# A change to a kernel

A Trainium2 kernel in raw Bass. Each change is traced through the code before it is run; then its result is given, and at the end why.

## The inputs

From the reference program:

~~~python
kernel_name = 'mk_gps_d1_gnn_r32_1caf4e'
~~~

The reference program's inputs, by name, type and shape:

~~~text
x: float32 [3125, 256]
src: int32 [50000]
dst: int32 [50000]
edge_attr_128: float32 [50000, 128]
L0_gnn_W_edge: float32 [128, 256]
L0_gnn_b_edge: float32 [256]
L0_gnn_W1: float32 [256, 256]
L0_gnn_b1: float32 [256]
L0_gnn_W2: float32 [256, 256]
L0_gnn_b2: float32 [256]
L0_gnn_eps: float32 []
L0_gnn_gamma: float32 [256]
L0_gnn_beta: float32 [256]
L0_mix_Wq: float32 [256, 256]
L0_mix_Wkv: float32 [512, 256]
L0_mix_Wproj: float32 [256, 256]
L0_mix_bproj: float32 [256]
L0_ffn_Wr: float32 [256, 8]
L0_ffn_br: float32 [8]
L0_ffn_ln_g: float32 [8, 256]
L0_ffn_ln_b: float32 [8, 256]
L0_ffn_W1: float32 [8, 256, 1024]
L0_ffn_b1: float32 [8, 1024]
L0_ffn_W2: float32 [8, 1024, 256]
L0_ffn_b2: float32 [8, 256]
~~~

## The kernel

This version passes the check below. Parts that the changes do not touch are left out, as marked.

~~~python
import concourse.bass as bass
from concourse import mybir
from contextlib import ExitStack
F32 = mybir.dt.float32
F32R = mybir.dt.float32r
I32 = mybir.dt.int32
ALU = mybir.AluOpType
ACT = mybir.ActivationFunctionType
AX = mybir.AxisListType
PE = mybir.EngineType.PE
DVE = mybir.EngineType.DVE
ACT_ENGINE = mybir.EngineType.Activation
POOL = mybir.EngineType.Pool
P = 128
NODES, DIM = 3125, 256
EDGES, EDGE_DIM = 50000, 128
EXPERTS, HIDDEN = 8, 1024
HEAD_DIM = 32
HALVES = DIM // P
TILE = 125
TILES = NODES // TILE
CHUNK_TILES = 5
CHUNKS = TILES // CHUNK_TILES
GT = 6
GROUP = GT * P
GROUPS = -(-EDGES // GROUP)
# ... lines 27 to 42 left out
W_COLS = HALVES * HIDDEN + HIDDEN // P * DIM
W_PIECE = 512
RAWS = 3
STORE_LAG = 6
# ... lines 47 to 57 stand in the diff
assert TAIL <= P and GROUPS % 2 == 0 and SLOTS <= LIST and YS == TOKS and MAIN % TOKS == 0 and MAIN % 2 == 0 and CHUNKS % 2 == 1 and 2 * (TILES + COL_CHUNKS) + 2 == GROUPS == SPLITS + 2
class Chain:
    def __init__(self, eng, sem, base=0):
        self.eng, self.sem, self.base, self.n = eng, sem, base, 0
# ... lines 62 to 65 left out
def build(nc, a, out):
    with ExitStack() as ctx:
        def sb(name, shape, dt=F32):
            return ctx.enter_context(nc.sbuf_tensor(name, shape, dt))
        def sem(name):
            return ctx.enter_context(nc.semaphore(name))
        node_table = nc.dram_tensor("node_table", [NODES, DIM], F32).ap()
# ... lines 73 to 79 left out
        xs = sb("xs", [P, TILES, DIM])
        work_offset = next_offset()
        work = sb("work", [P, 9216])
        wts_offset = next_offset()
        wts = sb("wts", [P, 10752])
        def view(t, lo, *dims):
            n = 1
            for d in dims:
                n *= d
            v = t[:, lo:lo + n]
            if len(dims) == 2:
                v = v.rearrange("p (a b) -> p a b", b=dims[1])
            if len(dims) == 3:
                v = v.rearrange("p (a b c) -> p a b c", b=dims[1], c=dims[2])
            return v
        ea = view(work, 0, 2, GT, EDGE_DIM)
        xg_work = view(work, 1536, 2, GT, DIM)
# ... lines 97 to 103 stand in the diff
        ob = view(work, 6400, 2, 2 * CHUNK_TILES, P)
        oa = view(work, 0, 2, 2 * CHUNK_TILES, P)
        rt = view(work, 0, 6, TILES, EXPERTS)
        oh = work[:, 5120:5120 + 4 * CHUNK_TILES * LIST].rearrange("p (u s t c) -> p u s t c", u=2, s=2, t=CHUNK_TILES)
        tok = view(work, 0, TOKS, DIM)
        xeT = view(work, 1024, 2, HALVES, P)
        hid = view(work, 1536, 2, HIDDEN)
        ys = view(work, 3584, YS, DIM)
        raw = [wts[:, u * W_PIECE:(u + 1) * W_PIECE] for u in range(RAWS)]
# ... lines 113 to 116 left out
        bias = view(wts, 5376, 2, HIDDEN + DIM)
# ... lines 118 to 130 left out
        rel = early[0:GROUPS, 1536:1536 + GROUP]
        src_i = early[0:GROUPS, 2304:2304 + GROUP].bitcast(I32)
        src_f = early[0:GROUPS, 3072:3072 + GROUP]
# ... lines 134 to 136 left out
        relT = sb("relT", [P, GROUPS, GT])
        srcT = sb("srcT", [P, GROUPS, GT], I32)
        idx_cur = sb("idx_cur", [P, GT], I32)
        base_row = sb("base_row", [1, P], I32)
        miss_i = sb("miss_i", [1, 1], I32)
        gstat = sb("gstat", [GROUPS, 4])
        w_edge = sb("w_edge", [P, DIM])
        eaT = sb("eaT", [P, 2, GT, P])
        w1 = sb("w1", [P, HALVES, DIM])
        w2_offset = next_offset()
        w2 = sb("w2", [P, HALVES, DIM])
# ... lines 148 to 151 left out
        wqT = sb("wqT", [P, HALVES, DIM])
        wkvT = sb("wkvT", [P, HALVES, 2 * DIM])
        wpT = sb("wpT", [P, HALVES, DIM])
# ... lines 155 to 160 left out
        b_edge = sb("b_edge", [P, DIM])
        cvec = sb("cvec", [P, 5, HALVES])
        B1, B2, GAMMA, BETA, BPROJ = range(5)
        eps1 = sb("eps1", [P, 1])
# ... lines 165 to 171 left out
        ident = sb("ident", [P, P])
# ... lines 173 to 175 left out
        st = sb("st", [P, TILES, 6])
        ln = sb("ln", [P, 8, TILES])
# ... lines 178 to 207 left out
        bank = [banks[:, i * 512:(i + 1) * 512] for i in range(8)]
        pair01 = banks[:, 0:2 * 512].rearrange("p (b c) -> p b c", b=2)
        eaT_out = pair01[:, :, 0:3 * P]
# ... lines 211 to 216 stand in the diff
        wc_sum = sem("wc_sum")
        wc_ready = sem("wc_ready")
        xw_done = sem("xw_done")
# ... lines 220 to 224 left out
        miss_known = sem("miss_known")
        small_in = sem("small_in")
        ids_in = sem("ids_in")
        pool_chain = sem("pool_chain")
# ... lines 229 to 240 stand in the diff
        tables_ready = sem("tables_ready")
        wT_ready = sem("wT_ready")
        wT_copied = sem("wT_copied")
# ... lines 244 to 252 left out
        onehot_ready = sem("onehot_ready")
# ... lines 254 to 298 left out
        x1_stored = [sem(f"x1_stored{c}") for c in range(CHUNKS)]
# ... lines 300 to 349 left out
        def node_rows(dram, sbuf, c):
            d = dram[c * CHUNK_TILES * TILE:(c + 1) * CHUNK_TILES * TILE, :].rearrange("(p t) d -> p (t d)", p=TILE)
            sbuf = sbuf.rearrange("p t d -> p (t d)")
            return [(d[0:DMA_ROWS], sbuf[0:DMA_ROWS]), (d[DMA_ROWS:TILE], sbuf[DMA_ROWS:TILE])]
        def load_edges(sp, g, n, u, fresh):
            if not fresh:
                sp.wait_ge(eaT_ps, n - 1)
            rows = a["edge_attr_128"][bass.ds(g * GROUP, GROUP), :].rearrange("(p j) d -> p (j d)", j=GT)
            sp.dma_start(ea[:, u].rearrange("p j d -> p (j d)"), rows).then_inc(ea_in[u], 16)
        def load_tail(sp, n, u):
            sp.wait_ge(eaT_ps, n - 1)
            sp.dma_start(ea[0:TAIL, u, 0], a["edge_attr_128"][(GROUPS - 1) * GROUP:EDGES, :]).then_inc(ea_in[u], 16)
# ... lines 362 to 378 left out
        def embed_tail(pe, n, u):
            pe.wait_ge(eaT_ready, n + 1)
            pe.wait_ge(sums_done, PAIRS * n)
            nc.tensor.matmul(bank[2][:, 0:DIM], eaT[:, u, 0], w_edge[:], start=True, stop=True).then_inc(e_ready, PAIRS)
# ... lines 383 to 404 left out
        def copy_window(act, n):
            act.wait_ge(agg_ready, n + 1)
            act.wait_ge(agg_T, n)
            nc.scalar.copy(agg, bank[5][:, 0:DIM]).then_inc(agg_copied, 1)
        def copy_edges(act, n, u, fresh, alone=0):
# ... lines 410 to 412 left out
            nc.scalar.copy(eaT[:, u].rearrange("p (b k) c -> p b (k c)", b=2), eaT_out).then_inc(eaT_ready, 1)
        def copy_tail(act, n, u):
            act.wait_ge(eaT_ps, n + 1)
            act.wait_ge(e_ready, PAIRS * (n - 1))
            nc.scalar.copy(eaT[:, u, 0], eaT_out[:, 0, 0:P]).then_inc(eaT_ready, 1)
# ... lines 418 to 429 left out
        def mark_from_psum(dve, g, u):
            dve.wait_ge(mx_ctx, g // 2)
            nc.vector.tensor_tensor(onehot[:, u], numbers.unsqueeze(1).to_broadcast([P, GT, P]),
                                    relT[:, g].unsqueeze(2).to_broadcast([P, GT, P]), ALU.is_equal).then_inc(onehot_ready, 1)
# ... lines 434 to 436 left out
        def add_tail(dve, n, r, b, u):
            dve.wait_ge(e_ready, PAIRS * (n + 1))
            dve.wait_ge(xg_in[b][0], 32 * r + 16)
            nc.vector.tensor_tensor(msg[:, u, 0], bank[2][:, 0:DIM], xg[b][:, 0], ALU.add).then_inc(sums_done, PAIRS)
        def add_nodes(dve, n, r, b, u):
            for q in range(PAIRS):
                dve.wait_ge(e_ready, PAIRS * n + q + 1)
                dve.wait_ge(xg_in[b][q], 32 * (r + 1))
                nc.vector.tensor_tensor(msg[:, u, 2 * q:2 * q + 2],
                                        bank[2 + q][:].rearrange("p (k c) -> p k c", k=2),
                                        xg[b][:, 2 * q:2 * q + 2], ALU.add).then_inc(sums_done, 1)
        def add_window(dve, n, start, mixed, fresh=False):
# ... lines 449 to 453 left out
            nc.vector.tensor_tensor(w, bank[5][:, DIM:2 * DIM].rearrange("p (h c) -> p h c", h=HALVES),
                                    w, ALU.add).then_inc(agg_read, 1)
# ... lines 456 to 473 left out
        def store_split(sp, i):
            e, lo = i // W_PIECES, i % W_PIECES * W_PIECE
            sp.wait_ge(raw_low, i + 1)
            sp.dma_start(split_table[e, :, lo:lo + W_PIECE], raw_hi[i % RAWS][:].bitcast(F32)).then_inc(split_stored[i % RAWS], 16)
            sp.dma_start(split_table[e, :, W_COLS + lo:W_COLS + lo + W_PIECE], raw_lo[i % RAWS][:].bitcast(F32)).then_inc(split_stored[i % RAWS], 16)
        def round_high(act, i):
# ... lines 480 to 482 left out
            nc.scalar.copy(raw_hi[i % RAWS][:], raw[i % RAWS]).then_inc(raw_high, 1)
        def round_low(dve, i):
# ... lines 485 to 487 left out
            nc.vector.tensor_tensor(raw_lo[i % RAWS][:], raw[i % RAWS], raw_hi[i % RAWS][:].bitcast(F32), ALU.subtract
# ... lines 489 to 491 left out
        def load_biases(sp, e):
            sp.dma_start(bias[:, e % 2, 0:HIDDEN], a["L0_ffn_b1"][e].partition_broadcast(P)).then_inc(bias_in[e % 2], 16)
            sp.dma_start(bias[:, e % 2, HIDDEN:HIDDEN + DIM], a["L0_ffn_b2"][e].partition_broadcast(P)).then_inc(bias_in[e % 2], 16)
        @block.sync
        def _(sp):
            def load_x(c):
                for d, s in node_rows(a["x"], xs[:, c * CHUNK_TILES:(c + 1) * CHUNK_TILES], c):
                    sp.dma_start(s, d).then_inc(x_in[c], 16)
            load_x(0)
            sp.wait_ge(ids_memset, 2)
            for name, t in (("dst", dst_i), ("src", src_i)):
                v = a[name]
# ... lines 504 to 525 stand in the diff
            for t, name in ((ln_g, "L0_ffn_ln_g"), (ln_b, "L0_ffn_ln_b")):
# ... lines 527 to 536 stand in the diff
                load_edges(sp, n, n, n % 2, False)
                with nc.allow_non_contiguous_dma(reason="small columns of constants"):
                    for s, d in loads[2 * (n - 2):2 * (n - 1)]:
# ... lines 540 to 545 left out
                if 0 <= c < CHUNKS:
                    for d, s in node_rows(a["x"], xs[:, c * CHUNK_TILES:(c + 1) * CHUNK_TILES], c):
# ... lines 548 to 553 left out
            sp.wait_ge(miss_known, 1)
# ... lines 555 to 580 left out
            sp.wait_ge(y_sum, CHUNKS - 1)
# ... lines 582 to 586 left out
            def weights_there(e):
                sp.wait_ge(bias_in[e % 2], 32 * (e // 2 + 1))
                sp.wait_ge(w_in[e % 2], 16 * (e // 2 + 1))
                sp.sem_inc(w_ready, 1)
            sp.wait_ge(tk_stored, 32 * CHUNKS)
# ... lines 592 to 609 left out
        def _(pool):
            step = Chain(pool, pool_chain)
            nc.gpsimd.iota(iota_i[:], pattern=[[1, P]], base=0, channel_multiplier=0).then_inc(consts_made, 1)
            nc.gpsimd.iota(part_i[:], pattern=[[1, 1]], base=0, channel_multiplier=1).then_inc(consts_made, 1)
            nc.gpsimd.iota(tokid_i[:].rearrange("p (c k) -> p c k", c=CHUNKS), pattern=[[CHUNK_TILES * TILE, CHUNKS], [1, CHUNK_TILES]], base=0,
                           channel_multiplier=CHUNK_TILES).then_inc(consts_made, 1)
            step(nc.gpsimd.memset(ident[:], 0.0))
            nc.gpsimd.affine_select(out=ident[:], in_=ident[:], compare_op=ALU.not_equal, fill=1.0, base=0,
                                    pattern=[[-1, P]], channel_multiplier=1).then_inc(consts_made, 1)
            nc.gpsimd.memset(ones[:], 1.0).then_inc(consts_made, 1)
            nc.gpsimd.memset(wc_rows[:], 0.0).then_inc(consts_made, 1)
            pool.wait_ge(consts_made, 6)
            nc.gpsimd.tensor_copy(turn_route[:, 0:P], ident[:]).then_inc(consts_made, 1)
            nc.gpsimd.tensor_copy(turn_route[:, P + HALVES * EXPERTS:], ident[:]).then_inc(consts_made, 1)
            step(nc.gpsimd.memset(below[:], 1.0))
            nc.gpsimd.affine_select(out=below[:], in_=below[:], compare_op=ALU.is_gt, fill=0.0, base=0,
                                    pattern=[[1, P]], channel_multiplier=-1).then_inc(consts_made, 1)
            step(nc.gpsimd.memset(blocks[:], 0.0))
            for b in range(P // HEAD_DIM):
                s = slice(b * HEAD_DIM, (b + 1) * HEAD_DIM)
                step(nc.gpsimd.memset(blocks[s, s], 1.0))
# ... lines 631 to 640 stand in the diff
                    pool.wait_ge(sums_done, PAIRS * (n - NB + 1))
                for j in range(tiles):
                    pool.indirect_dma_start(out=xg[n % NB][0:rows, j], out_offset=None, in_=node_table,
                                            in_offset=bass.IndirectOffsetOnAxis(ap=srcT[0:rows, n, j:j + 1], axis=0)
                                            ).then_inc(xg_in[n % NB][j // 2], 16)
            pool.wait_ge(miss_known, 1)
            again = pool.value_load(miss_i[0:1, 0:1], min_val=0, max_val=1)
            with pool.If(again > 0):
                with pool.Fori(0, WINDOWS) as w:
                    with pool.Fori(0, GROUPS) as g:
# ... lines 651 to 654 left out
                        nc.gpsimd.tensor_copy(idx_cur[:], srcT[:, bass.ds(g, 1)].rearrange("p a j -> p (a j)")
                                              ).then_inc(idx_ready, 1)
                        pool.wait_ge(idx_ready, m + 1)
                        pool.sem_inc(pool_passed, 1)
# ... lines 659 to 664 left out
            for c in range(1, CHUNKS):
                pool.wait_ge(y_relu, 2 * c + 2)
                nc.gpsimd.tensor_tensor(y_cur[c], y_cur[c], qT[:, :, c * CHUNK_TILES * TILE:(c + 1) * CHUNK_TILES * TILE],
                                        ALU.add).then_inc(y_sum, 1)
            pool.wait_ge(tk_stored, 32 * CHUNKS)
# ... lines 670 to 672 left out
            def fetch(j, r, u, fresh):
# ... lines 674 to 678 left out
                pool.sem_inc(pool_passed, 1)
# ... lines 680 to 682 left out
            def put(j, u, b, fresh=False):
# ... lines 684 to 688 left out
                pool.sem_inc(pool_passed, 1)
                pool.indirect_dma_start(out=out, out_offset=bass.IndirectOffsetOnAxis(ap=rowc[:, u:u + 1], axis=0),
                                        in_=ys[:, b], in_offset=None, bounds_check=NODES - 1, oob_is_err=False,
                                        compute_op=ALU.add).then_inc(acc_in, 16)
# ... lines 693 to 713 left out
        def _(pe):
            pe.wait_ge(consts_made, 12)
            def keep_busy(b, n):
# ... lines 717 to 728 stand in the diff
                if c == 0:
                    pe.wait_ge(wc_ready, 2)
                pe.wait_ge(xT_copied, 3 * c + 3)
                lo = c * CHUNK_TILES * TILE
                for j, (a0, n) in enumerate(((0, SPLIT), (SPLIT, CHUNK_TILES - SPLIT))):
                    first = XROWS - EXPERTS - (j * CHUNKS + c) * EXPERTS
                    for h in range(HALVES):
                        last = nc.tensor.matmul(bank[7][0:XROWS, 0:n * TILE], wc_rows[:, h, first:first + XROWS],
# ... lines 737 to 776 stand in the diff
                if t == 0:
                    pe.wait_ge(miss_known, 1)
                else:
                    pe.wait_ge(mx_qT, t)
                for k in range(HALVES):
                    last = nc.tensor.matmul(bank[6][0:TILE, :], qT[:, k, t * TILE:(t + 1) * TILE], wkvT[:, k], start=(k == 0), stop=(k == 1))
                last.then_inc(mx_kv, 1)
            def mix_q(t):
                pe.wait_ge(mx_kv_out, 3 * t + 3)
                pe.wait_ge(mx_k, t + 1)
                for o in range(HALVES):
                    for k in range(HALVES):
                        last = nc.tensor.matmul(bank[6][:, o * P:o * P + TILE], wqT[:, k, o * P:(o + 1) * P],
# ... lines 790 to 830 left out
                        last = nc.tensor.matmul(bank[6 + o][:, 0:COLS], attn_w[:, h, o * P:(o + 1) * P], qn[:, h],
                                                start=(h == 0), stop=(h == 1))
                    last.then_inc(ao_ps, 1)
# ... lines 834 to 840 stand in the diff
                if n + 1 < GROUPS:
                    transpose_group(n + 1)
                if n < GROUPS - 1:
                    embed_edges(pe, n, n % 2, n == 0)
                else:
                    embed_tail(pe, n, n % 2)
# ... lines 847 to 852 stand in the diff
                    aggregate(pe, n - 1, (n - 1) % 2, n == 1)
                if n < 2 * TILES:
                    if n % 2 == 0:
# ... lines 856 to 869 left out
            with pe.If(again > 0):
# ... lines 871 to 873 left out
                nc.tensor.transpose(bank[4][:, GT * GROUPS:(GT + 1) * GROUPS], rel[:, 0:P], ident[0:GROUPS, 0:GROUPS]).then_inc(pass_T, 1)
# ... lines 875 to 994 left out
            def slot_down(j, e, fresh):
# ... lines 996 to 1001 left out
                for k in range(HIDDEN // P):
                    if k % 4 == 0:
                        pe.wait_ge(hidT_low, 2 * j + k // 4 + 1)
                    lo = HALVES * HIDDEN + k * DIM
# ... lines 1006 to 1039 left out
            second = pe.value_load(more_i[0:1, 0:1], min_val=0, max_val=1)
            with pe.If(second > 0):
                slots(MAIN, SLOTS - MAIN)
            with pe.Else():
# ... lines 1044 to 1062 stand in the diff
                act.wait_ge(xT_ps, c + 1)
# ... lines 1064 to 1085 stand in the diff
                if t >= 1:
                    act.wait_ge(mx_k, t)
                    act.wait_ge(mx_ctx, t)
                nc.scalar.activation(ek[0:TILE], bank[6][0:TILE, 0:DIM], ACT.Exp).then_inc(mx_kv_out, 1)
                nc.scalar.activation(bank[6][0:TILE, 0:DIM], bank[6][0:TILE, 0:DIM], ACT.Relu).then_inc(mx_kv_out, 1)
                nc.scalar.copy(v_t[0:TILE, :, 0:P], bank[6][0:TILE, DIM:2 * DIM].rearrange("p (h c) -> p h c", h=HALVES)
# ... lines 1092 to 1102 left out
            def copy_attn_w():
                act.wait_ge(attn_w_ps, 2)
                nc.scalar.copy(attn_w[:], bank[7][:].rearrange("p (h c) -> p h c", h=2)).then_inc(attn_w_copied, 1)
# ... lines 1106 to 1116 left out
                                         bias=cvec[:, BPROJ, o:o + 1]).then_inc(ao_ready, 1)
            def copy_group(n):
                if n < GROUPS - 1:
# ... lines 1120 to 1131 stand in the diff
                    else:
                        mix_q(n // 2 - 1)
                if n == DEN0:
# ... lines 1135 to 1150 left out
                if n == 4:
                    act.wait_ge(weights_in, WEIGHT_DMAS * 16)
                    nc.scalar.copy(w1_hi[:], w1[:]).then_inc(w12_high, 1)
                if n == 6:
                    nc.scalar.copy(w2_hi[:], w2[:]).then_inc(w12_high, 1)
# ... lines 1156 to 1166 left out
            def high_h(c, u):
# ... lines 1168 to 1171 left out
                nc.scalar.copy(h_hi[:, u], hT[:, :, c * COLS:(c + 1) * COLS]).then_inc(h_high, 1)
# ... lines 1173 to 1195 left out
            nc.scalar.activation(bns[:, 1], bns[:, 0], ACT.Sqrt).then_inc(bn_sd, 1)
# ... lines 1197 to 1202 left out
            nc.scalar.activation(ln[0:TILE, 6:8], ln[0:TILE, 2:4], ACT.Sqrt).then_inc(l2_sd, 1)
# ... lines 1204 to 1228 left out
            act.wait_ge(tk_ready, CHUNKS)
# ... lines 1230 to 1242 left out
            def slot_high(j, u, fresh):
# ... lines 1244 to 1246 left out
                nc.scalar.copy(xeT_hi[:, u], xeT[:, u]).then_inc(xe_hi, 1)
# ... lines 1248 to 1279 left out
        def _(dve):
            step = Chain(dve, dve_chain)
            def moments_to_ln(chain, t, n):
                s = st[0:TILE, bass.ds(t, n)].rearrange("p t s -> p s t")
                L = ln[0:TILE, :, bass.ds(t, n)]
                chain(nc.vector.tensor_tensor(L[:, 0], s[:, 1], s[:, 4], ALU.subtract))
                chain(nc.vector.tensor_tensor(L[:, 1], s[:, 1], s[:, 4], ALU.add))
                chain(nc.vector.tensor_tensor(L[:, 0], L[:, 0], L[:, 0], ALU.mult))
                chain(nc.vector.tensor_tensor(L[:, 2], s[:, 2], s[:, 5], ALU.add))
                chain(nc.vector.scalar_tensor_tensor(out=L[:, 2], in0=L[:, 2], scalar=4.0 / DIM, in1=L[:, 0],
                                                     op0=ALU.mult, op1=ALU.add))
# ... lines 1291 to 1349 stand in the diff
            step(nc.vector.scalar_tensor_tensor(out=span, in0=dst_f, scalar=float(FAR), in1=rel,
                                                op0=ALU.is_lt, op1=ALU.mult))
            nc.vector.tensor_reduce(gstat[:, 1:2], span, AX.X, ALU.max).then_inc(top_ready, 1)
            dve.wait_ge(top_T, 1)
            step(nc.vector.tensor_reduce(gstat[0:1, 3:4], bank[6][0:1, 0:GROUPS], AX.X, ALU.max))
            nc.vector.tensor_scalar(miss_i[:], gstat[0:1, 3:4], float(WINDOW), None, ALU.is_ge).then_inc(miss_known, 1)
            dve.wait_ge(miss_known, 1)
            def mix_h(t):
# ... lines 1358 to 1360 left out
                nc.vector.scalar_tensor_tensor(out=w, in0=qT[:, :, t * TILE:(t + 1) * TILE], scalar=eps1[:], in1=w,
                                               op0=ALU.mult, op1=ALU.add).then_inc(mx_h, 1)
            def h_group(n):
                if n % 2 == 0 and n < 2 * TILES:
                    if n // 2 % CHUNK_TILES == 0:
                        dve.wait_ge(xT_copied, 3 * (n // 2 // CHUNK_TILES + 1))
                    mix_h(n // 2)
            def mix_k(t):
# ... lines 1369 to 1371 left out
                nc.vector.scalar_tensor_tensor(out=k_t[0:TILE], in0=ek[0:TILE], scalar=1.0, in1=bank[6][0:TILE, 0:DIM],
                                               op0=ALU.min, op1=ALU.add).then_inc(mx_k, 1)
            def mix_q(t):
                dve.wait_ge(mx_q_out, 2 * t + 2)
                nc.vector.scalar_tensor_tensor(out=qT[:, :, t * TILE:(t + 1) * TILE], in0=eq[:], scalar=1.0, in1=by_half(bank[6]),
                                               op0=ALU.min, op1=ALU.add).then_inc(mx_qT, 1)
            def mask_context():
                dve.wait_ge(mx_ctx, TILES)
                for h in range(HALVES):
                    c = bank[7][:, h * (P + 2):h * (P + 2) + P + 1]
                    nc.vector.tensor_tensor(ctx_m[:, h], c[:, 0:P], blocks[:], ALU.mult).then_inc(ctx_masked, 1)
# ... lines 1383 to 1389 left out
            def attn_norm(c):
# ... lines 1391 to 1393 left out
                nc.vector.scalar_tensor_tensor(out=qn, in0=dinv[:, c % 2], scalar=1e6,
                                               in1=qT[:, :, c * COLS:(c + 1) * COLS],
                                               op0=ALU.min, op1=ALU.mult).then_inc(qn_ready, 1)
            def windows_from(g):
                return nc.values_load_multi_w_load_instructions(base_row[0:1, g:g + GT], engines=(DVE,), min_val=0,
# ... lines 1399 to 1401 left out
            for n in range(GROUPS):
                if n + 1 < GROUPS:
                    h_group(n + 1)
                last = n == GROUPS - 1
                if n >= 2:
# ... lines 1407 to 1412 stand in the diff
                    mark_window(dve, n, n % 2)
                else:
                    if n == 2:
# ... lines 1416 to 1435 left out
                if n == 5:
                    dve.wait_ge(w12_high, 1)
                    nc.vector.tensor_tensor(w1_lo[:], w1[:], w1_hi[:].bitcast(F32), ALU.subtract).then_inc(w12_low, 1)
                if n == 7:
                    dve.wait_ge(w12_high, 2)
                    nc.vector.tensor_tensor(w2_lo[:], w2[:], w2_hi[:].bitcast(F32), ALU.subtract).then_inc(w12_low, 1)
# ... lines 1442 to 1449 left out
            with dve.If(again > 0):
                nc.vector.tensor_scalar(rel, rel, float(WINDOW), None, ALU.is_ge).then_inc(pass_tables, 1)
                dve.wait_ge(pass_tables, 1)
                nc.vector.scalar_tensor_tensor(out=rel, in0=dst_f, scalar=float(4 * FAR), in1=rel,
                                               op0=ALU.add, op1=ALU.mult).then_inc(pass_tables, 1)
                dve.wait_ge(pass_tables, 2)
                nc.vector.tensor_scalar(rel, rel, float(4 * FAR), None, ALU.subtract).then_inc(pass_tables, 1)
# ... lines 1457 to 1461 left out
                nc.vector.memset(relT[:, GROUPS - 1], -4.0 * FAR).then_inc(pass_tables, 1)
# ... lines 1463 to 1465 left out
                with dve.Fori(0, WINDOWS) as w:
                    dve.wait_ge(pass_done, w + 1)
                    dve.sem_inc(pass_begun, 1)
# ... lines 1469 to 1473 left out
                    nc.vector.tensor_scalar(relT[:], relT[:], float(WINDOW), None, ALU.subtract).then_inc(pass_done, 1)
# ... lines 1475 to 1514 left out
            nc.vector.tensor_scalar(bns[:, 0], mv[:, :, 1], LN_EPS, None, ALU.add).then_inc(bn_step, 1)
# ... lines 1516 to 1519 left out
            nc.vector.tensor_tensor(bns[:, 3], cvec[:, BETA], bns[:, 0], ALU.subtract).then_inc(bn_step, 1)
            dve.wait_ge(x_again, 32 * CHUNKS)
# ... lines 1522 to 1536 left out
            nc.vector.tensor_tensor(y_cur[0], y_cur[0], qT[:, :, 0:CHUNK_TILES * TILE], ALU.add).then_inc(y_first, 1)
            for c in range(CHUNKS):
                for b, m in enumerate((2, 2, 1)):
# ... lines 1540 to 1544 left out
                    nc.vector.tensor_tensor(rows, turned, rows, ALU.add).then_inc(x1_ready, 1)
# ... lines 1546 to 1552 left out
            dve.wait_ge(x1_stats, CHUNKS)
            L = [ln[0:TILE, k] for k in range(8)]
# ... lines 1555 to 1558 left out
            nc.vector.tensor_scalar(L[3], L[3], LN_EPS, None, ALU.add).then_inc(l2_step, 1)
# ... lines 1560 to 1562 left out
            dve.wait_ge(lg_added, 3 * CHUNKS)
# ... lines 1564 to 1566 left out
            nc.vector.scalar_tensor_tensor(out=L[5], in0=L[1], scalar=-0.5, in1=L[4],
                                           op0=ALU.mult, op1=ALU.mult).then_inc(l2_step, 1)
# ... lines 1569 to 1572 left out
            for s, src in ((0, lg), (1, R[:, 3])):
# ... lines 1574 to 1577 left out
                if s == 1:
                    nc.vector.tensor_tensor(S[:, 2], S[:, 1], S[:, 0], ALU.subtract).then_inc(gate_in, 1)
# ... lines 1580 to 1583 left out
            nc.vector.tensor_tensor(R[:, 2], R[:, 0], R[:, 1], ALU.add).then_inc(cnt_ready, 1)
# ... lines 1585 to 1605 left out
            nc.vector.tensor_tensor(S[:, 5], S[:, 3], S[:, 4], ALU.mult).then_inc(gate_ready, 1)
# ... lines 1607 to 1643 left out
            dve.wait_ge(list_step, CHUNKS)
# ... lines 1645 to 1659 left out
            def slot_bias(j, u, e, fresh):
                for c in range(2):
# ... lines 1662 to 1665 left out
                    nc.vector.tensor_tensor(hid[:, u, c * 512:(c + 1) * 512], bank[1 + c][:], b1, ALU.add).then_inc(hid_b, 1)
            def slot_copy(j, fresh):
                for c in range(2):
# ... lines 1669 to 1671 left out
                    nc.vector.tensor_tensor(hidT_lo[:, 4 * c:4 * c + 4], bank[3 + c][:].rearrange("p (k c) -> p k c", k=4),
                                            hidT_hi[:, 4 * c:4 * c + 4].bitcast(F32), ALU.subtract).then_inc(hidT_low, 1)
# ... lines 1674 to 1731 left out
~~~

## The check

Each version is built for the chip and then run in the instruction-level simulator with its race detector on. The run must end, and the outputs must be finite and agree with the reference within bounds. A version can fail by a data race, a semaphore race, a deadlock, NaN or inf, wrong values, a read of memory that it has not written, or a refusal by the build. The simulator fills memory that was never written with NaN and refuses most reads of bytes that still belong to an earlier tile. The race detector takes semaphore waits and drains, with what follows from them, as order. Queue order serves between TensorE's matmuls and transposes, except in the row-tile case below; on another engine it does not order a compute instruction's write after an earlier compute instruction's read, whatever the distance. It also counts as data races, when nothing orders them, two engines on one PSUM bank and 32-partition quadrant, reads included; two matmuls from different row tiles of one tiling mode into one bank and quadrant; and two Pool instructions in which different Q7 cores both read or both write the same 16 partitions, the cores being counted from each operand's start partition. A wait on an engine's compute instruction covers its earlier compute instructions. Most reads of SBUF or PSUM bytes last written under another tensor's name are refused, padding included.

## Change 1, to the kernel above

~~~diff
--- before.py
+++ after.py
@@ -47,11 +47,11 @@
 W_PIECES = W_COLS // W_PIECE
 SPLITS = EXPERTS * W_PIECES
 CONST_DMAS = 10
-WEIGHT_DMAS = 7
+WEIGHT_DMAS = 5
 SPLIT = 3
 XROWS = 2 * CHUNKS * EXPERTS
-STAGES = 4
-LEAD = ((0,), (1, 2), (3, 4))
+ROUNDS = ((0, 1), (1, 2), (2, 3), (3, 5))
+BY_POOL = 3
 FAR = 8192
 LN_EPS = 1e-5
 DMA_ROWS = 112
@@ -97,7 +97,7 @@
         xg = [xg_work[:, 0], xg_work[:, 1]]
         msg = view(work, 4608, 2, GT, DIM)
         onehot = view(work, 7680, 2, GT, P)
-        table_stage = view(work, 1536, STAGES * CHUNK_TILES, DIM).rearrange("p (u t) d -> p u t d", u=STAGES)
+        table_stage = [view(t, o, CHUNK_TILES, DIM) for t, o in ((work, 1536), (work, 2816), (work, 4096), (work, 5376), (wts, 0))]
         w_natural = view(work, 7168, 8, DIM)
         z1 = view(work, 0, 2, HALVES, COLS)
         y_cur = [view(work, o, HALVES, CHUNK_TILES * TILE) for o in (0, 1250, 5120, 6370, 7620)]
@@ -211,6 +211,7 @@
         numbers = bank[7][:, 3 * P:4 * P]
         x_in = [sem(f"x_in{c}") for c in range(CHUNKS)]
         consts_in = sem("consts_in")
+        w_edge_in = sem("w_edge_in")
         weights_in = sem("weights_in")
         xT_ps = sem("xT_ps")
         xT_copied = sem("xT_copied")
@@ -229,12 +230,15 @@
         pool_passed = sem("pool_passed")
         consts_made = sem("consts_made")
         dve_chain = sem("dve_chain")
+        stats_ready = sem("stats_ready")
         var_ready = sem("var_ready")
         sd_ready = sem("sd_ready")
         ln_ready = sem("ln_ready")
         xn_ready = sem("xn_ready")
-        rows_ready = sem("rows_ready")
-        rows_stored = [sem(f"rows_stored{i}") for i in range(STAGES)]
+        xn_last = sem("xn_last")
+        rows_pool = sem("rows_pool")
+        rows_dve = sem("rows_dve")
+        rows_stored = sem("rows_stored")
         ids_memset = sem("ids_memset")
         rel_ready = sem("rel_ready")
         ids_T = sem("ids_T")
@@ -504,22 +508,9 @@
                 full = (GROUPS - 1) * GROUP
                 sp.dma_start(t[0:GROUPS - 1], v[0:full].rearrange("(g e) -> g e", e=GROUP)).then_inc(ids_in, 16)
                 sp.dma_start(t[GROUPS - 1:GROUPS, 0:TAIL], v[full:EDGES].unsqueeze(0)).then_inc(ids_in, 16)
-            load_x(2)
+            load_x(3)
             load_x(4)
-            weights = [
-                (w_natural[:, 0:2], a["L0_mix_Wq"].rearrange("(r p) c -> p r c", p=P)),
-                (w_natural[:, 2:6], a["L0_mix_Wkv"].rearrange("(r p) c -> p r c", p=P)),
-                (w_natural[:, 6:8], a["L0_mix_Wproj"].rearrange("(r p) c -> p r c", p=P)),
-                (w_edge[:], a["L0_gnn_W_edge"]),
-                (w1[:], a["L0_gnn_W1"].rearrange("(k p) c -> p k c", p=P)),
-                (w2[:], a["L0_gnn_W2"].rearrange("(k p) c -> p k c", p=P)),
-                (eps1[:], a["L0_gnn_eps"].partition_broadcast(P)),
-            ]
-            assert len(weights) == WEIGHT_DMAS
-            for s, d in weights:
-                sp.dma_start(s, d).then_inc(weights_in, 16)
             load_edges(sp, 0, 0, 0, True)
-            load_edges(sp, 1, 1, 1, True)
             loads = [(br[:], a["L0_ffn_br"].partition_broadcast(P))]
             for n, name in enumerate(("L0_gnn_b1", "L0_gnn_b2", "L0_gnn_gamma", "L0_gnn_beta", "L0_mix_bproj")):
                 loads.append((cvec[:, n], a[name].rearrange("(h p) -> p h", p=P)))
@@ -527,10 +518,18 @@
                 for h in range(HALVES):
                     loads.append((t[:, :, h], a[name][:, h * P:(h + 1) * P].rearrange("e p -> p e")))
             assert len(loads) == CONST_DMAS
-            for c in range(CHUNKS):
-                sp.wait_ge(rows_ready, c + 1)
-                for d, s in node_rows(node_table, table_stage[:, c % STAGES], c):
-                    sp.dma_start(d, s).then_inc(rows_stored[c % STAGES], 16)
+            for c, ready, n in ((0, rows_pool, 1), (1, rows_pool, 2), (4, rows_dve, 1), (2, rows_pool, 3), (3, rows_dve, 2)):
+                sp.wait_ge(ready, n)
+                for d, s in node_rows(node_table, table_stage[c], c):
+                    sp.dma_start(d, s).then_inc(rows_stored, 16)
+            sp.dma_start(w_edge[:], a["L0_gnn_W_edge"]).then_inc(w_edge_in, 16)
+            sp.dma_start(w_natural[:, 2:6], a["L0_mix_Wkv"].rearrange("(r p) c -> p r c", p=P)).then_inc(weights_in, 16)
+            load_edges(sp, 1, 1, 1, True)
+            sp.dma_start(w_natural[:, 0:2], a["L0_mix_Wq"].rearrange("(r p) c -> p r c", p=P)).then_inc(weights_in, 16)
+            sp.dma_start(w_natural[:, 6:8], a["L0_mix_Wproj"].rearrange("(r p) c -> p r c", p=P)).then_inc(weights_in, 16)
+            sp.dma_start(w1[:], a["L0_gnn_W1"].rearrange("(k p) c -> p k c", p=P)).then_inc(weights_in, 16)
+            sp.dma_start(w2[:], a["L0_gnn_W2"].rearrange("(k p) c -> p k c", p=P)).then_inc(weights_in, 16)
+            sp.wait_ge(rows_stored, 32 * CHUNKS)
             for i in range(RAWS):
                 load_raw(sp, i)
             for n in range(2, GROUPS - 1):
@@ -631,10 +630,35 @@
             nc.gpsimd.memset(tiny[:], 1e-30).then_inc(consts_made, 1)
             nc.gpsimd.memset(qT[:, :, NODES:NODES_PAD], 0.0).then_inc(consts_made, 1)
             nc.gpsimd.memset(v_t[:], 1.0).then_inc(consts_made, 1)
+            def moments(r):
+                lo, hi = ROUNDS[r]
+                pool.wait_ge(stats_ready, r + 1)
+                v = st[0:TILE, lo * CHUNK_TILES:hi * CHUNK_TILES].rearrange("p t s -> p s t")
+                L = ln[0:TILE, :, lo * CHUNK_TILES:hi * CHUNK_TILES]
+                step(nc.gpsimd.tensor_tensor(L[:, 0], v[:, 1], v[:, 4], ALU.subtract))
+                step(nc.gpsimd.tensor_tensor(L[:, 1], v[:, 1], v[:, 4], ALU.add))
+                step(nc.gpsimd.tensor_tensor(L[:, 0], L[:, 0], L[:, 0], ALU.mult))
+                step(nc.gpsimd.tensor_tensor(L[:, 2], v[:, 2], v[:, 5], ALU.add))
+                step(nc.gpsimd.tensor_scalar(L[:, 2], L[:, 2], 1.0 / DIM, LN_EPS, ALU.mult, ALU.add))
+                step(nc.gpsimd.tensor_scalar(L[:, 0], L[:, 0], 0.25, None, ALU.mult))
+                step(nc.gpsimd.tensor_tensor(L[:, 2], L[:, 2], L[:, 0], ALU.add))
+                pool.sem_inc(var_ready, 1)
+            def add_bias(c):
+                if c == 0:
+                    pool.wait_ge(small_in, 48)
+                pool.wait_ge(xn_ready, CHUNK_TILES * (c + 1))
+                nc.gpsimd.tensor_tensor(table_stage[c][0:TILE], xs[0:TILE, c * CHUNK_TILES:(c + 1) * CHUNK_TILES],
+                                        b_edge[0:TILE].unsqueeze(1).to_broadcast([TILE, CHUNK_TILES, DIM]), ALU.add
+                                        ).then_inc(rows_pool, 1)
+            for r in range(3):
+                moments(r)
+            add_bias(0)
+            moments(3)
+            for c in range(1, BY_POOL):
+                add_bias(c)
             nc.gpsimd.memset(hT[:], 0.0).then_inc(h_zero, 1)
-            for u in range(STAGES):
-                pool.wait_ge(rows_stored[u], 32 * len(range(u, CHUNKS, STAGES)))
-            pool.wait_ge(tables_ready, 5)
+            pool.wait_ge(rows_stored, 32 * CHUNKS)
+            pool.wait_ge(tables_ready, 2)
             for n in range(GROUPS):
                 rows, tiles = (P, GT) if n < GROUPS - 1 else (TAIL, 1)
                 if n >= NB:
@@ -717,12 +741,19 @@
                 for i in range(n):
                     nc.tensor.matmul(bank[b][:, 0:P], ones[:], ones[:], start=True, stop=True)
             def x_transpose(c):
-                pe.wait_ge(xn_ready, CHUNK_TILES * (c + 1))
-                pe.wait_ge(xT_copied, 3 * c)
+                if c < CHUNKS - 1:
+                    pe.wait_ge(xn_ready, CHUNK_TILES * (c + 1))
+                else:
+                    pe.wait_ge(xn_last, CHUNK_TILES)
+                if c == 1:
+                    pe.wait_ge(wc_ready, 1)
+                    pe.wait_ge(tables_ready, 2)
+                if c >= 2:
+                    pe.wait_ge(xT_copied, 3 * (c - 1))
                 for k in range(CHUNK_TILES):
                     for h in range(HALVES):
                         o = ((k % 2) * HALVES + h) * TILE
-                        last = nc.tensor.transpose(bank[k // 2][:, o:o + TILE],
+                        last = nc.tensor.transpose(bank[3 * (c % 2) + k // 2][:, o:o + TILE],
                                                    xs[0:TILE, c * CHUNK_TILES + k, h * P:(h + 1) * P], ident[0:TILE, 0:TILE])
                 last.then_inc(xT_ps, 1)
             def x_route(c):
@@ -737,40 +768,46 @@
                                                 qT[:, h, lo + a0 * TILE:lo + (a0 + n) * TILE], start=(c == 0 and j == 0 and h == 0),
                                                 stop=(c == CHUNKS - 1), skip_group_check=True)
                 last.then_inc(xw_done, 1)
-            pe.wait_ge(small_in, 32)
+            pe.wait_ge(small_in, 48)
             for k in range(HALVES):
                 last = nc.tensor.matmul(bank[3][:, 0:EXPERTS], ones[:], wr[:, k], start=(k == 0), stop=(k == 1))
             last.then_inc(wc_sum, 1)
             keep_busy(0, 16)
             pe.wait_ge(rel_ready, 1)
-            nc.tensor.transpose(bank[6][0:1, 0:GROUPS], gstat[:, 0:1], ident[0:GROUPS, 0:GROUPS])
-            for j in range(GT):
-                nc.tensor.transpose(bank[4][:, j * GROUPS:(j + 1) * GROUPS], rel[:, j:GROUP:GT], ident[0:GROUPS, 0:GROUPS])
-            nc.tensor.transpose(bank[4][:, GT * GROUPS:(GT + 1) * GROUPS], rel[:, 0:P], ident[0:GROUPS, 0:GROUPS])
             for j in range(GT):
                 nc.tensor.transpose(bank[5][:, j * GROUPS:(j + 1) * GROUPS], src_f[:, j:GROUP:GT], ident[0:GROUPS, 0:GROUPS])
             nc.tensor.transpose(bank[5][:, GT * GROUPS:(GT + 1) * GROUPS], src_f[:, 0:P], ident[0:GROUPS, 0:GROUPS]).then_inc(ids_T, 1)
             x_transpose(0)
+            x_transpose(1)
             x_route(0)
-            x_transpose(1)
             x_transpose(2)
             x_route(1)
-            pe.wait_ge(weights_in, WEIGHT_DMAS * 16)
-            pe.wait_ge(tables_ready, 5)
-            for rb in range(8):
-                for k in range(HALVES):
-                    if rb < 2:
-                        o = bank[3][:, k * 256 + rb * P:k * 256 + (rb + 1) * P]
-                    elif rb < 6:
-                        o = bank[4 + k][:, (rb - 2) * P:(rb - 1) * P]
-                    else:
-                        o = bank[6][:, k * 256 + (rb - 6) * P:k * 256 + (rb - 5) * P]
-                    last = nc.tensor.transpose(o, w_natural[:, rb, k * P:(k + 1) * P], ident[:])
-            last.then_inc(wT_ready, 1)
             x_transpose(3)
             x_route(2)
             x_transpose(4)
             x_route(3)
+            pe.wait_ge(xT_copied, 3 * (CHUNKS - 1))
+            pe.wait_ge(rel_ready, 2)
+            nc.tensor.transpose(bank[5][0:1, 0:GROUPS], gstat[:, 0:1], ident[0:GROUPS, 0:GROUPS])
+            for j in range(GT):
+                nc.tensor.transpose(bank[6][:, j * GROUPS:(j + 1) * GROUPS], rel[:, j:GROUP:GT], ident[0:GROUPS, 0:GROUPS])
+            nc.tensor.transpose(bank[6][:, GT * GROUPS:(GT + 1) * GROUPS], rel[:, 0:P], ident[0:GROUPS, 0:GROUPS]).then_inc(ids_T, 1)
+            def turn_weights():
+                pe.wait_ge(weights_in, WEIGHT_DMAS * 16)
+                pe.wait_ge(miss_known, 1)
+                for rb in range(2, 6):
+                    for k in range(HALVES):
+                        last = nc.tensor.transpose(bank[5 + k][:, (rb - 2) * P:(rb - 1) * P], w_natural[:, rb, k * P:(k + 1) * P],
+                                                   ident[:])
+                last.then_inc(wT_ready, 1)
+                pe.wait_ge(wT_copied, 2)
+                for rb in range(2):
+                    for i in range(2):
+                        for k in range(HALVES):
+                            last = nc.tensor.transpose(bank[5 + i][:, k * 256 + rb * P:k * 256 + (rb + 1) * P],
+                                                       w_natural[:, 6 * i + rb, k * P:(k + 1) * P], ident[:])
+                last.then_inc(wT_ready, 1)
+                pe.wait_ge(wT_copied, 4)
             def transpose_group(n):
                 transpose_edges(pe, n, n // 2, n % 2, n == 0, GT if n < GROUPS - 1 else 1).then_inc(eaT_ps, 1)
             def mix_kv(t):
@@ -834,7 +871,7 @@
             pe.wait_ge(xT_copied, 3 * CHUNKS)
             transpose_group(0)
             x_route(4)
-            pe.wait_ge(wT_copied, 4)
+            pe.wait_ge(w_edge_in, 16)
             for n in range(GROUPS):
                 if n >= 2:
                     turn_window(pe, n - 2)
@@ -847,6 +884,7 @@
                 if n == 0:
                     pe.wait_ge(top_ready, 1)
                     nc.tensor.transpose(bank[6][0:1, 0:GROUPS], gstat[:, 1:2], ident[0:GROUPS, 0:GROUPS]).then_inc(top_T, 1)
+                    turn_weights()
                 if n == DEN0:
                     attn_weights()
                 if n >= 1:
@@ -1044,19 +1082,21 @@
                 pe.nop()
         @block.scalar
         def _(act):
+            for c in (1, 2):
+                for d, s in node_rows(a["x"], xs[:, c * CHUNK_TILES:(c + 1) * CHUNK_TILES], c):
+                    act.dma_start(s, d).then_inc(x_in[c], 16)
             act.dma_start(b_edge[:], a["L0_gnn_b_edge"].partition_broadcast(P)).then_inc(small_in, 16)
             with nc.allow_non_contiguous_dma(reason="small columns of constants"):
                 act.dma_start(wr[:], a["L0_ffn_Wr"].rearrange("(k p) e -> p k e", p=P)).then_inc(small_in, 16)
-            for c in (1, 3):
-                for d, s in node_rows(a["x"], xs[:, c * CHUNK_TILES:(c + 1) * CHUNK_TILES], c):
-                    act.dma_start(s, d).then_inc(x_in[c], 16)
-            act.wait_ge(consts_made, 12)
-            def normalise_x(r, chunks):
-                lo, hi = chunks[0] * CHUNK_TILES, (chunks[-1] + 1) * CHUNK_TILES
+            act.dma_start(eps1[:], a["L0_gnn_eps"].partition_broadcast(P)).then_inc(small_in, 16)
+            nc.scalar.preload_act_table(ACT.Sqrt)
+            def normalise_x(r):
+                lo, hi = ROUNDS[r]
+                tiles = slice(lo * CHUNK_TILES, hi * CHUNK_TILES)
                 act.wait_ge(var_ready, r + 1)
-                nc.scalar.activation(ln[0:TILE, 3, lo:hi], ln[0:TILE, 2, lo:hi], ACT.Sqrt).then_inc(sd_ready, 1)
+                nc.scalar.activation(ln[0:TILE, 3, tiles], ln[0:TILE, 2, tiles], ACT.Sqrt).then_inc(sd_ready, 1)
                 act.wait_ge(ln_ready, r + 1)
-                for t in range(lo, hi):
+                for t in range(lo * CHUNK_TILES, (lo + 1) * CHUNK_TILES):
                     nc.scalar.activation(xs[0:TILE, t], xs[0:TILE, t], ACT.Identity, bias=ln[0:TILE, 5, t:t + 1],
                                          scale=ln[0:TILE, 4, t:t + 1]).then_inc(xn_ready, 1)
             def copy_xT(c):
@@ -1064,22 +1104,15 @@
                 for b, m in enumerate((2, 2, 1)):
                     t = c * CHUNK_TILES + 2 * b
                     nc.scalar.copy(qT[:, :, t * TILE:(t + m) * TILE].rearrange("p h (m c) -> p h m c", m=m),
-                                   bank[b][:, 0:m * HALVES * TILE].rearrange("p (m h c) -> p h m c", m=m, h=HALVES)
+                                   bank[3 * (c % 2) + b][:, 0:m * HALVES * TILE].rearrange("p (m h c) -> p h m c", m=m, h=HALVES)
                                    ).then_inc(xT_copied, 1)
-            normalise_x(0, LEAD[0])
+            for r in range(3):
+                normalise_x(r)
             copy_xT(0)
-            normalise_x(1, LEAD[1])
-            copy_xT(1)
-            normalise_x(2, LEAD[2])
-            copy_xT(2)
-            act.wait_ge(wT_ready, 1)
-            nc.scalar.copy(wqT[:], bank[3][:].rearrange("p (k c) -> p k c", k=2)).then_inc(wT_copied, 1)
-            for k in range(2):
-                nc.scalar.copy(wkvT[:, k], bank[4 + k][:]).then_inc(wT_copied, 1)
-            nc.scalar.copy(wpT[:], bank[6][:].rearrange("p (k c) -> p k c", k=2)).then_inc(wT_copied, 1)
-            for c in range(3, CHUNKS):
+            normalise_x(3)
+            for c in range(1, CHUNKS):
                 copy_xT(c)
-            act.wait_ge(xn_ready, TILES)
+            act.wait_ge(xn_ready, TILES - CHUNK_TILES)
             nc.scalar.preload_act_table(ACT.Exp)
             def mix_kv(t):
                 act.wait_ge(mx_kv, t + 1)
@@ -1120,12 +1153,21 @@
                     copy_edges(act, n, n % 2, n < 2)
                 else:
                     copy_tail(act, n, n % 2)
+            def copy_weights():
+                act.wait_ge(wT_ready, 1)
+                for k in range(2):
+                    nc.scalar.copy(wkvT[:, k], bank[5 + k][:]).then_inc(wT_copied, 1)
+                act.wait_ge(wT_ready, 2)
+                for t, b in ((wqT, 5), (wpT, 6)):
+                    nc.scalar.copy(t[:], bank[b][:].rearrange("p (k c) -> p k c", k=2)).then_inc(wT_copied, 1)
             copy_group(0)
             act.wait_ge(xw_done, CHUNKS)
             nc.scalar.copy(xw[:], bank[7][0:XROWS, 0:SPLIT * TILE]).then_inc(xw_copied, 1)
             for n in range(GROUPS):
                 if n + 1 < GROUPS:
                     copy_group(n + 1)
+                if n == 0:
+                    copy_weights()
                 if 1 <= n <= 2 * TILES:
                     if n % 2 == 1:
                         mix_kv(n // 2)
@@ -1291,59 +1333,69 @@
                 chain(nc.vector.tensor_scalar(L[:, 2], L[:, 2], 0.25, LN_EPS, ALU.mult, ALU.add))
             nc.vector.memset(dst_i, FAR).then_inc(ids_memset, 1)
             nc.vector.memset(src_i, 0).then_inc(ids_memset, 1)
-            def norm_of_x(r, chunks):
-                lo, n = chunks[0] * CHUNK_TILES, len(chunks) * CHUNK_TILES
-                for c in chunks:
-                    dve.wait_ge(x_in[c], 32)
-                    for t in range(c * CHUNK_TILES, (c + 1) * CHUNK_TILES):
-                        last = nc.vector.bn_stats(st[0:TILE, t], xs[0:TILE, t])
-                step(last)
-                moments_to_ln(step, lo, n)
-                dve.sem_inc(var_ready, 1)
+            def stats_of(c):
+                dve.wait_ge(x_in[c], 32)
+                for t in range(c * CHUNK_TILES, (c + 1) * CHUNK_TILES):
+                    last = nc.vector.bn_stats(st[0:TILE, t], xs[0:TILE, t])
+                return last
+            def scale_of(r):
+                lo, n = ROUNDS[r][0] * CHUNK_TILES, (ROUNDS[r][1] - ROUNDS[r][0]) * CHUNK_TILES
                 dve.wait_ge(sd_ready, r + 1)
                 step(nc.vector.reciprocal(ln[0:TILE, 4, lo:lo + n], ln[0:TILE, 3, lo:lo + n]))
                 nc.vector.scalar_tensor_tensor(out=ln[0:TILE, 5, lo:lo + n], in0=ln[0:TILE, 1, lo:lo + n], scalar=-0.5,
                                                in1=ln[0:TILE, 4, lo:lo + n], op0=ALU.mult, op1=ALU.mult).then_inc(ln_ready, 1)
+            def normalise_x(c):
+                dve.wait_ge(ln_ready, len(ROUNDS))
+                for t in range(c * CHUNK_TILES, (c + 1) * CHUNK_TILES):
+                    nc.vector.tensor_scalar(xs[0:TILE, t], xs[0:TILE, t], ln[0:TILE, 4, t:t + 1], ln[0:TILE, 5, t:t + 1],
+                                            ALU.mult, ALU.add).then_inc(xn_last, 1)
             def add_bias(c):
-                dve.wait_ge(xn_ready, CHUNK_TILES * (c + 1))
-                if c >= STAGES:
-                    dve.wait_ge(rows_stored[c % STAGES], 32)
-                nc.vector.tensor_tensor(table_stage[0:TILE, c % STAGES], xs[0:TILE, c * CHUNK_TILES:(c + 1) * CHUNK_TILES],
+                if c < CHUNKS - 1:
+                    dve.wait_ge(xn_ready, CHUNK_TILES * (c + 1))
+                else:
+                    dve.wait_ge(xn_last, CHUNK_TILES)
+                nc.vector.tensor_tensor(table_stage[c][0:TILE], xs[0:TILE, c * CHUNK_TILES:(c + 1) * CHUNK_TILES],
                                         b_edge[0:TILE].unsqueeze(1).to_broadcast([TILE, CHUNK_TILES, DIM]), ALU.add
-                                        ).then_inc(rows_ready, 1)
-            norm_of_x(0, LEAD[0])
+                                        ).then_inc(rows_dve, 1)
+            stats_of(0).then_inc(stats_ready, 1)
+            scale_of(0)
+            stats_of(1).then_inc(stats_ready, 1)
+            stats_of(2).then_inc(stats_ready, 1)
+            dve.wait_ge(ids_in, 64)
+            nc.vector.tensor_copy(src_f, src_i).then_inc(rel_ready, 1)
+            scale_of(1)
+            stats_of(3)
+            scale_of(2)
+            stats_of(4).then_inc(stats_ready, 1)
+            tail = slice((GT + 1) * GROUPS - 1, (GT + 1) * GROUPS)
+            dve.wait_ge(ids_T, 1)
+            nc.vector.tensor_copy(srcT[:], bank[5][:, 0:GT * GROUPS].rearrange("p (j g) -> p g j", j=GT)
+                                  ).then_inc(tables_ready, 1)
+            dve.wait_ge(tables_ready, 1)
+            nc.vector.tensor_copy(srcT[:, GROUPS - 1, 0:1], bank[5][:, tail]).then_inc(tables_ready, 1)
+            scale_of(3)
+            normalise_x(4)
+            dve.wait_ge(small_in, 48)
+            add_bias(4)
+            add_bias(3)
             dve.wait_ge(wc_sum, 1)
             dve.wait_ge(consts_made, 12)
             nc.vector.scalar_tensor_tensor(out=wc, in0=bank[3][:, 0:EXPERTS].unsqueeze(1).to_broadcast([P, HALVES, EXPERTS]),
                                            scalar=-1.0 / DIM, in1=wr[:], op0=ALU.mult, op1=ALU.add).then_inc(wc_ready, 1)
             dve.wait_ge(wc_ready, 1)
             nc.vector.tensor_copy(wc_rows[:, :, XROWS - EXPERTS:XROWS], wc).then_inc(wc_ready, 1)
-            dve.wait_ge(ids_in, 64)
             step(nc.vector.tensor_copy(dst_f, dst_i))
             step(nc.vector.tensor_reduce(gstat[:, 0:1], dst_f, AX.X, ALU.min))
             step(nc.vector.tensor_scalar(gstat[:, 0:1], gstat[:, 0:1], 0.0, float(NODES - 1), ALU.max, ALU.min))
             step(nc.vector.tensor_scalar(rel, dst_f, gstat[:, 0:1], None, ALU.subtract))
-            step(nc.vector.tensor_copy(src_f, src_i))
             nc.vector.memset(gstat[:, 2:3], 0.0).then_inc(rel_ready, 1)
-            norm_of_x(1, LEAD[1])
-            dve.wait_ge(small_in, 32)
-            add_bias(0)
             step(nc.vector.tensor_copy(iota_f[:], iota_i[:]))
-            dve.wait_ge(ids_T, 1)
-            tail = slice((GT + 1) * GROUPS - 1, (GT + 1) * GROUPS)
-            nc.vector.tensor_copy(srcT[:], bank[5][:, 0:GT * GROUPS].rearrange("p (j g) -> p g j", j=GT)
+            dve.wait_ge(ids_T, 2)
+            nc.vector.tensor_copy(relT[:], bank[6][:, 0:GT * GROUPS].rearrange("p (j g) -> p g j", j=GT)
                                   ).then_inc(tables_ready, 1)
-            nc.vector.tensor_copy(relT[:], bank[4][:, 0:GT * GROUPS].rearrange("p (j g) -> p g j", j=GT)
-                                  ).then_inc(tables_ready, 1)
-            nc.vector.tensor_copy(base_row[:, 0:GROUPS], bank[6][0:1, 0:GROUPS]).then_inc(tables_ready, 1)
-            dve.wait_ge(tables_ready, 3)
-            nc.vector.tensor_copy(srcT[:, GROUPS - 1, 0:1], bank[5][:, tail]).then_inc(tables_ready, 1)
-            nc.vector.tensor_copy(relT[:, GROUPS - 1, 0:1], bank[4][:, tail]).then_inc(tables_ready, 1)
-            norm_of_x(2, LEAD[2])
-            for c in range(1, CHUNKS - 1):
-                add_bias(c)
-            add_bias(CHUNKS - 1)
-            dve.wait_ge(weights_in, WEIGHT_DMAS * 16)
+            nc.vector.tensor_copy(base_row[:, 0:GROUPS], bank[5][0:1, 0:GROUPS]).then_inc(tables_ready, 1)
+            dve.wait_ge(tables_ready, 4)
+            nc.vector.tensor_copy(relT[:, GROUPS - 1, 0:1], bank[6][:, tail]).then_inc(tables_ready, 1)
             step(nc.vector.tensor_scalar(eps1[:], eps1[:], 1.0, None, ALU.add))
             step(nc.vector.tensor_copy(part_f[:], part_i[:]))
             step(nc.vector.tensor_copy(tokid[:], tokid_i[:]))
@@ -1407,6 +1459,8 @@
                     add_window(dve, n - 2, starts[(n - 2) % GT], mixed_by(n + 1), n == 2)
                 if n >= 2:
                     dve.wait_ge(agg_ready, n - 1)
+                if n == 0:
+                    dve.wait_ge(wT_ready, 2)
                 if last:
                     mark_tail(dve, n % 2)
                 elif n < 2 or n > 2 * TILES:
~~~

### Trace

Step 1. Hunks in order.
- Constants: WEIGHT_DMAS becomes 5; ROUNDS and BY_POOL replace STAGES and LEAD.
- `table_stage`: five buffers, work 1536, 2816, 4096, 5376 and wts 0, each 1280 columns.
- Semaphores: w_edge_in, stats_ready, xn_last, rows_pool, rows_dve, one rows_stored.
- SP: x chunks 3 and 4, new store order, weight loads after the stores, a wait for rows_stored.
- Pool: variance, bias for chunks 0 to 2, tables_ready 2.
- PE: x transposes alternate banks 0-2 and 3-5; src ids in bank 5, rel ids in bank 6, minima in bank 5; `turn_weights` moves into n == 0.
- ACT: x chunks 1 and 2, eps1, four rounds, `copy_weights` at n == 0; the consts_made wait goes.
- DVE: split statistics, chunk 4 normalised, chunks 3 and 4 biased, a wT_ready 2 wait at n == 0.

Step 2. Staging space. The work stages end at 5376 + 1280 = 6656; `ea` ends at 1536 and `w_natural` begins at 7168, so neither is touched. Stage 4 covers wts 0..1280, where `raw` occupies 0..1536. SP runs `sp.wait_ge(rows_stored, 32 * CHUNKS)` before `load_raw`. Ten DMAs give exactly 160, and both waiters ask for 160, so no partial count is used. The definition of `early` is left out; its place relative to wts cannot be read from the print.

Step 3. DMA totals. weights_in receives Wkv, Wq, Wproj, w1 and w2: 5 × 16 = 80, which equals the waits. small_in receives b_edge, wr and eps1: 48, and every printed wait is 48. w_edge_in is 16, awaited before `embed_edges`. The `eps1` addition on DVE follows its small_in 48 wait.

Step 4. Can the early handshake cycle?
- DVE runs stats_of(0), then waits for sd_ready 1. Pool moments(0) needs stats_ready 1; ACT's Sqrt needs var_ready 1. Closed.
- scale_of(2) needs moments(2), which needs stats_ready 3, given before scale_of(1).
- DVE then waits for ids_T 1. PE needs small_in 48 and rel_ready 1, the latter from the src_f copy already issued.
- scale_of(3) needs sd_ready 4. ACT reaches it after copy_xT(0), which needs x_transpose(0), which needs xn_ready 5. Pool reaches moments(3) after add_bias(0), which also needs xn_ready 5. Neither needs scale_of(3).
- x_transpose(1) waits for wc_ready 1. DVE gives it after add_bias(3), which needs xn_ready 20; ACT reaches that after copy_xT(0) only, not copy_xT(1). No cycle appears.

Step 5. Variance and in-place writes. Old: ((a+b)·4/256 + d²)·0.25 + eps. New: (a+b)/256 + eps + 0.25·d². They are equal, and each Pool step is passed through `step`; the body of Chain is left out. ROUNDS[3] covers tiles 15..24, while ACT normalises 15..19 only (`(lo + 1) * CHUNK_TILES`) and DVE 20..24. xn_ready therefore ends at 20, as ACT's last wait expects. Does DVE's write of xs chunk 4 race with its own `bn_stats` reads? Queue order would not suffice, but `dve.wait_ge(ln_ready, len(ROUNDS))` is met by DVE's own later instruction, and that wait covers earlier ones. Pool reads st after stats_ready 4, which follows stats_of(3) on the same engine. All Pool operands of the new operations start at partition 0 and lie in SBUF; the Trainium skill's PSUM page bars only PSUM operands there.

Step 6. PSUM banks before the loop.
- Bank 3 holds the wc sum, bank 5 the src ids. x_transpose(1) overwrites 3-5 after wc_ready 1 and tables_ready 2, both following DVE's reads.
- x_transpose(2) uses 0-2 after xT_copied 3; (3) uses 3-5 after 6; (4) uses 0-2 after 9.
- The rel transposes use bank 6, unused until then, and bank 5 after `pe.wait_ge(xT_copied, 3 * (CHUNKS - 1))` = 12, which covers chunk 3's copy out of 5.
- 7 × 66 = 462 columns fit one bank. The `tail` column 461 is the last transpose's.
- relT's tail write waits for tables_ready 4, after the full copy.

Step 7. turn_weights. PE at n = 0 needs top_ready, sent by DVE before its loop, then miss_known 1. DVE reads bank 6 for the maximum before miss_known, and reads banks 5 and 6 for the tables earlier still. Four row blocks × 2 halves fill 5 and 6; ACT copies give wT_copied 2; the second fill writes 5 for Wq and 6 for Wproj, columns k·256 + rb·128, matching `(k c)`. PE waits for 4. mix_kv(0) into bank 6 and aggregate(0) at n = 1 into bank 5 come later in PE order. ACT reaches copy_weights after copy_group(1), whose input transpose_group(1) PE issues before turn_weights, and after xw_done 5, issued before the loop. Some of copy_edges' waits are left out, but the printed e_ready producer, embed_edges(0), also precedes turn_weights.

Step 8. Is w_natural (7168..9216) overwritten while PE still reads it? onehot is 7680..9216 and msg slot 1 is 6144..7680. DVE executes `dve.wait_ge(wT_ready, 2)` before the first mark_window, and the second wT_ready rides on the last transpose. add_nodes for slot 1 comes later. That wait cannot block for ever: nothing in step 7 needs DVE past miss_known.

Step 9. Removed waits. ACT no longer waits for consts_made. Its first writes to qT follow PE's transposes, and PE waits for consts_made 12 first; v_t writes follow mx_kv. DVE writes wc_rows after its own consts_made 12. Pool's weaker tables_ready 2 covers both srcT writes, which is all the gather reads from the tables; node_table is complete at rows_stored 160. DVE's register reads of base_row come after chained steps that cover the copy.

Step 10. The second load of x into xs. Its direct waits are partly unseen, but SP has passed rows_stored 160, hence both add_bias engines' reads, and `load_edges` with eaT_ps, which follows PE's transposes of x.

Step 11. Weighing. No printed line leads to a cycle, an unordered access or a wrong number. The riskiest new access is the late read of w_natural under onehot, closed by `dve.wait_ge(wT_ready, 2)`; next is stage 4 in wts, closed towards raw by the rows_stored wait, with `early` unseen. The forecast is that the version passes, with a data race the likeliest alternative.

Verdict before the run: it passes the check (chance of passing: 80 in 100).

### Result

The version passed the check.

## Why change 1 passed

A near version failed with a data race:

~~~text
RaceCondition: Single-core race (core 0)
WRITE(work) without proper synchronization with prior op READ(work) which is PE instruction #123, but this WRITE is only synchronized with PE instructions through #122.
Prior Instruction I-2710 :  PE Matmult wait:S[miss_known]>=1 out=[dt.float32@banks_set+2560:[[4096, 128], [1, 128]]] in=[dt.float32@ident_set:[[128, 128], [1, 128]], dt.float32@work_set+7680:[[9216, 128], [1, 128]]] start_tensor_calc=True stop_tensor_calc=True is_transpose=True tile_size=(128, 128) tile_position=(0, 0) 
[cut]
~~~

From that version to this one:

~~~diff
--- before.py
+++ after.py
@@ -1460,4 +1460,6 @@
                 if n >= 2:
                     dve.wait_ge(agg_ready, n - 1)
+                if n == 0:
+                    dve.wait_ge(wT_ready, 2)
                 if last:
                     mark_tail(dve, n % 2)
~~~

The passing version depends on the new DVE line `dve.wait_ge(wT_ready, 2)` at n == 0. The kernel before the change turned the weights ahead of the `top_T` transpose. There DVE's `dve.wait_ge(top_T, 1)` covered those earlier PE reads, because by the check's rule a wait on a compute instruction covers that engine's earlier compute instructions. The change puts `turn_weights()` after that transpose, so `top_T` no longer covers them.

The near version lacks only the wait. Its message names a PE transpose with `wait:S[miss_known]>=1`, reading `work_set+7680` into `banks_set+2560`. That is row block 2 of `w_natural` (7168 + 2·256) going to bank 5, the first transpose of `turn_weights`. Instruction #122 is likely the `top_T` transpose. The WRITE's own line is cut; it is likely `mark_window` at n = 0, since `onehot` also starts at 7680.

The value 2 orders the second batch as well: it reads row blocks 6 and 7, columns 8704 to 9216, inside onehot slot 1, and no printed line but this wait orders the n = 1 mark after them. Blocks 0 and 1, columns 7168 to 7680, overlap msg slot 1, but `add_nodes` for group 1 waits for an `e_ready` that PE gives only after `turn_weights`. A wait for 1 was not run. The wait does not deadlock: PE's second batch needs only ACT's first two copies.

On a chip. No chip run of this version is shown, and a pass in the simulator leaves that open.

The trace in hindsight. The forecast was right. Step 8 decided it: it set `w_natural` (7168 to 9216) against `onehot` (7680 to 9216) and closed on the wait that the near version lacks. Recounted: 6656, 80, 48, 160, 462 and column 461 all hold. Step 2 left `early` against stage 4 open, step 10 rested partly on unseen load waits, step 5 on the body of Chain, and step 7 on `copy_edges`' left-out waits. The pass settles these for the paths and inputs of the simulated run only.

To carry over. When reads of an overlaid buffer move behind the instruction whose semaphore used to cover them, recheck every later writer of those bytes and find a wait that covers the last moved read, not only the first.
